# First version of a three-stage, software-pipelined macaron kernel (tree FFN, gated linear recurrence, tree FFN) in raw engine programs with hand-placed semaphores

A Trainium2 kernel in raw Bass, reviewed for correctness before it was run.

## The reference

~~~python
import numpy as np
import jax
import jax.numpy as jnp
def _softmax(x, axis=-1):
    return jax.nn.softmax(x, axis=axis)
def _gelu(x):
    return jax.nn.gelu(x, approximate=True)
def _silu(x):
    return jax.nn.silu(x)
def _sigmoid(x):
    return jax.nn.sigmoid(x)
def _layernorm(x, axis=-1, eps=1e-05):
    m = jnp.mean(x, axis=axis, keepdims=True)
    v = jnp.var(x, axis=axis, keepdims=True)
    return (x - m) / jnp.sqrt(v + eps)
def _scatter_add(tgt, idx, src, axis=0):
    return tgt.at[idx].add(src)
def _segment_sum(src, seg, n):
    return jax.ops.segment_sum(src, seg, n)
kernel_name = 'mk_macaron_d1_jaxref_r2_359466'
def setup_inputs(seed: int=0):
    np.random.seed(seed)
    _w = jnp.asarray
    def _L0_attn_setup():
        import jax, jax.numpy as jnp
        import numpy as np
        DIM = 512
        MULT = 1
        HID = DIM * MULT
        C = 8.0
        key = jax.random.key(seed)
        k_x, k_wa, k_wx, k_lam = jax.random.split(key, 4)
        B, T = (8, 2048)
        x = jax.random.normal(k_x, (B, T, DIM), dtype=jnp.float32)
        std = DIM ** (-0.5)
        Wa = jax.random.normal(k_wa, (HID, DIM), dtype=jnp.float32) * std
        Wx = jax.random.normal(k_wx, (HID, DIM), dtype=jnp.float32) * std
        ba = jnp.zeros((HID,), dtype=jnp.float32)
        bx = jnp.zeros((HID,), dtype=jnp.float32)
        lo = float(np.log(0.9 / 0.1))
        hi = float(np.log(0.999 / 0.001))
        Lam = jax.random.uniform(k_lam, (HID,), dtype=jnp.float32, minval=lo, maxval=hi)
        return {'x': x, 'Wa': Wa, 'Wx': Wx, 'ba': ba, 'bx': bx, 'Lam': Lam}
    _L0_attn_in = _L0_attn_setup()
    def _L0_ffn_setup():
        import jax, jax.numpy as jnp
        import numpy as np
        D_MODEL = 512
        DEPTH = 8
        M = 2 ** DEPTH
        N_INTERNAL = M - 1
        B, T = (8, 2048)
        def _leaf_probs(gate):
            BT = gate.shape[0]
            lp = jnp.ones((BT, M), dtype=gate.dtype)
            for level in range(DEPTH):
                n = 2 ** level
                half = M // (2 * n)
                g = gate[:, n - 1:2 * n - 1]
                f = jnp.stack([1.0 - g, g], axis=-1)
                f = jnp.broadcast_to(f[..., None], (BT, n, 2, half))
                lp = lp * f.reshape(BT, M)
            return lp
        key = jax.random.key(seed)
        ks = jax.random.split(key, 7)
        x = jax.random.normal(ks[0], (B, T, D_MODEL), dtype=jnp.float32)
        Wq = jax.random.normal(ks[1], (D_MODEL, D_MODEL), dtype=jnp.float32) * 0.02
        routers = jax.random.normal(ks[2], (N_INTERNAL, D_MODEL), dtype=jnp.float32) * 0.02
        leaf_keys = jax.random.normal(ks[3], (M, D_MODEL), dtype=jnp.float32) * 0.02
        leaf_values = jax.random.normal(ks[4], (M, D_MODEL), dtype=jnp.float32) * 0.02
        Wout_w = jax.random.normal(ks[5], (D_MODEL, D_MODEL), dtype=jnp.float32) * 0.02
        Wout_b = jax.random.normal(ks[6], (D_MODEL,), dtype=jnp.float32) * 0.02
        return {'x': x, 'Wq': Wq, 'routers': routers, 'leaf_keys': leaf_keys, 'leaf_values': leaf_values, 'Wout_w': Wout_w, 'Wout_b': Wout_b}
    _L0_ffn_in = _L0_ffn_setup()
    _d = {'L0_attn_x': _L0_attn_in['x'], 'L0_attn_Wa': _L0_attn_in['Wa'], 'L0_attn_Wx': _L0_attn_in['Wx'], 'L0_attn_ba': _L0_attn_in['ba'], 'L0_attn_bx': _L0_attn_in['bx'], 'L0_attn_Lam': _L0_attn_in['Lam'], 'L0_ffn_Wq': _L0_ffn_in['Wq'], 'L0_ffn_routers': _L0_ffn_in['routers'], 'L0_ffn_leaf_keys': _L0_ffn_in['leaf_keys'], 'L0_ffn_leaf_values': _L0_ffn_in['leaf_values'], 'L0_ffn_Wout_w': _L0_ffn_in['Wout_w'], 'L0_ffn_Wout_b': _L0_ffn_in['Wout_b']}
    _x0 = _d['L0_attn_x']
    _d['L0_attn_x'] = jax.random.normal(jax.random.fold_in(jax.random.key(seed), 1), (8, 2048, 512), dtype=_x0.dtype)
    del _x0
    return _d
def reference(L0_attn_x, L0_attn_Wa, L0_attn_Wx, L0_attn_ba, L0_attn_bx, L0_attn_Lam, L0_ffn_Wq, L0_ffn_routers, L0_ffn_leaf_keys, L0_ffn_leaf_values, L0_ffn_Wout_w, L0_ffn_Wout_b):
    def _L0_attn_ref(x, Wa, Wx, ba, bx, Lam):
        import jax, jax.numpy as jnp
        import numpy as np
        DIM = 512
        MULT = 1
        HID = DIM * MULT
        C = 8.0
        r = jax.nn.sigmoid(jnp.einsum('btd,dh->bth', x, Wa) + ba)
        i = jax.nn.sigmoid(jnp.einsum('btd,dh->bth', x, Wx) + bx)
        a = jax.nn.sigmoid(Lam)
        at = a * jnp.exp(-r * jnp.log(jnp.asarray(C, x.dtype)))
        bt = jnp.sqrt(1.0 - at * at) * (i * x)
        def combine(e1, e2):
            a1, b1 = e1
            a2, b2 = e2
            return (a2 * a1, a2 * b1 + b2)
        _, y = jax.lax.associative_scan(combine, (at, bt), axis=1)
        return y
    def _L0_ffn_ref(x, Wq, routers, leaf_keys, leaf_values, Wout_w, Wout_b):
        import jax, jax.numpy as jnp
        import numpy as np
        D_MODEL = 512
        DEPTH = 8
        M = 2 ** DEPTH
        N_INTERNAL = M - 1
        B, T = (8, 2048)
        def _leaf_probs(gate):
            BT = gate.shape[0]
            lp = jnp.ones((BT, M), dtype=gate.dtype)
            for level in range(DEPTH):
                n = 2 ** level
                half = M // (2 * n)
                g = gate[:, n - 1:2 * n - 1]
                f = jnp.stack([1.0 - g, g], axis=-1)
                f = jnp.broadcast_to(f[..., None], (BT, n, 2, half))
                lp = lp * f.reshape(BT, M)
            return lp
        Bv, Tv, d = x.shape
        q = jnp.einsum('btd,ed->bte', x, Wq)
        q_flat = q.reshape(Bv * Tv, d)
        gate = jax.nn.sigmoid(q_flat @ routers.T)
        leaf_prob = _leaf_probs(gate)
        ret = (leaf_prob @ leaf_values).reshape(Bv, Tv, d)
        return jnp.einsum('btd,ed->bte', ret, Wout_w) + Wout_b
    x = L0_attn_x
    x = x + 0.5 * _L0_ffn_ref(_layernorm(x, axis=-1), L0_ffn_Wq, L0_ffn_routers, L0_ffn_leaf_keys, L0_ffn_leaf_values, L0_ffn_Wout_w, L0_ffn_Wout_b)
    x = x + _L0_attn_ref(_layernorm(x, axis=-1), L0_attn_Wa, L0_attn_Wx, L0_attn_ba, L0_attn_bx, L0_attn_Lam)
    x = x + 0.5 * _L0_ffn_ref(_layernorm(x, axis=-1), L0_ffn_Wq, L0_ffn_routers, L0_ffn_leaf_keys, L0_ffn_leaf_values, L0_ffn_Wout_w, L0_ffn_Wout_b)
    return x
_drawn_inputs = setup_inputs
def setup_inputs(seed=0):
    import zlib
    import numpy as np
    out = dict(_drawn_inputs(seed))
    spreads = {'L0_attn_ba': (0.0, 0.8), 'L0_attn_bx': (0.0, 0.577)}
    factors = {'L0_attn_Lam': 8.0,
     'L0_ffn_Wq': 8.0,
     'L0_ffn_routers': 8.0,
     'L0_ffn_leaf_values': 8.0,
     'L0_ffn_Wout_w': 8.0,
     'L0_ffn_Wout_b': 2.965}
    for name, (base, spread) in spreads.items():
        noise = np.random.default_rng([zlib.crc32(name.encode()), seed]).standard_normal(out[name].shape)
        drawn = base * np.exp(spread * noise) if base else spread * noise
        out[name] = jnp.asarray(drawn.astype(out[name].dtype))
    for name, factor in factors.items():
        out[name] = (out[name] * factor).astype(out[name].dtype)
    return out
~~~

## The kernel

A first version; none has passed the check yet.

The kernel streams 32 groups of 512 tokens through three overlapped stages: the first FFN on group s, the recurrence gates and scan on group s-1, and the recurrence add, second FFN and store on group s-2. Wq and the routers fold into one matrix and the leaf values, Wout and bias into another. All large products run as fp16 hi/lo pairs scaled by powers of two. PSUM is a ring of 40 jobs over eight banks, where each job waits for the release of the job eight places earlier. Each engine runs four unrolled warm-up steps, a dynamic loop of six trips of four steps, and a static tail.

~~~python
import numpy as np
import concourse.bass as bass
from concourse import mybir
from contextlib import ExitStack
def macaron_kernel(
    nc: bass.Bass,
    x_in: bass.AP,
    w_a: bass.AP,
    w_x: bass.AP,
    b_a: bass.AP,
    b_x: bass.AP,
    lam: bass.AP,
    w_q: bass.AP,
    routers: bass.AP,
    leaf_values: bass.AP,
    w_out: bass.AP,
    b_out: bass.AP,
    out: bass.AP,
):
    fp32, fp16, i32 = mybir.dt.float32, mybir.dt.float16, mybir.dt.int32
    ALU = mybir.AluOpType
    ACT = mybir.ActivationFunctionType
    AX = mybir.AxisListType
    RMAX = bass.bass_isa.ReduceOp.max
    P = 128
    B, T, D = x_in.shape
    NODES = routers.shape[0]
    LEAVES = leaf_values.shape[0]
    HALF = LEAVES // 2
    DEPTH = LEAVES.bit_length() - 1
    KD = D // P
    KL = LEAVES // P
    GT = 512
    TILES = GT // P
    GROUPS = B * T // GT
    PER_SEQ = T // GT
    BANKS = 8
    UNROLL = 4
    FIRST, LOOPS = 4, (GROUPS - 4) // UNROLL - 1
    LAST = FIRST + UNROLL * LOOPS
    assert D == GT and NODES == LEAVES - 1 and KL == 2 and UNROLL % PER_SEQ == 0
    EPS = 1e-5
    LOG_C = float(np.log(8.0))
    XN = 2.0 ** 8
    ROOT = 2.0 ** 7
    HIDDEN_SCALE = ROOT * 2.0 ** (DEPTH - 1)
    TOP = 14
    EXPONENT = 0x7F800000
    ROOT_SCALE = (0.5 / XN) ** 2
    N1_T, Y_T, LOGITS1, N3_T, LEAF1_T, LOGITS3, Y1, LEAF3_T, N2_T = 0, 6, 10, 14, 20, 22, 24, 29, 34
    R_JOB, I_JOB, Y3_JOB = [4, 12, 18, 28], [5, 13, 19, 31], [32, 33, 38, 39]
    JOBS = 40
    Y1_BANK = [(Y1 + t) % BANKS for t in range(TILES)]
    R_BANK, I_BANK, Y3_BANK = ([j % BANKS for j in jobs] for jobs in (R_JOB, I_JOB, Y3_JOB))
    assert JOBS % BANKS == 0
    LOADS = 12
    DVE_SIGN = 1 + (DEPTH - 1)
    DVE_LEAVES = DVE_SIGN + 1
    DVE_SIGN_READ = DVE_LEAVES + 5
    DVE_T1 = DVE_SIGN_READ + 1 + 2 * KD
    DVE_T2 = DVE_T1 + KD
    DVE_PEAK = DVE_T2 + KD + 3 + 8
    x_g = x_in.rearrange("b t d -> (b t) d").rearrange("(g t p) d -> g p t d", t=TILES, p=P)
    out_g = out.rearrange("b t d -> (b t) d").rearrange("(g t p) d -> g p t d", t=TILES, p=P)
    ctx = ExitStack()
    with ctx:
        def sb(name, shape, dt=fp32):
            return ctx.enter_context(nc.sbuf_tensor(name, shape, dt))
        def sem(name):
            return ctx.enter_context(nc.semaphore(name))
        bank = [ctx.enter_context(nc.psum_tensor(f"bank{i}", [P, 512], fp32)) for i in range(BANKS)]
        x_rows = [sb(f"x_rows{i}", [P, TILES, D]) for i in range(2)]
        res = [sb(f"res{i}", [P, TILES, D]) for i in range(UNROLL)]
        norm1 = sb("norm1", [P, TILES, D])
        norm2 = sb("norm2", [P, TILES, D])
        norm3 = sb("norm3", [P, TILES, D])
        n1h, n1l = sb("n1h", [P, KD, GT], fp16), sb("n1l", [P, KD, GT], fp16)
        n3h, n3l = sb("n3h", [P, KD, GT], fp16), sb("n3l", [P, KD, GT], fp16)
        n2h = [sb(f"n2h{i}", [P, KD, GT], fp16) for i in range(2)]
        n2l = [sb(f"n2l{i}", [P, KD, GT], fp16) for i in range(2)]
        n2f = sb("n2f", [P, KD, GT])
        gate1, gate3 = sb("gate1", [P, TILES, LEAVES]), sb("gate3", [P, TILES, LEAVES])
        prob1, prob3 = sb("prob1", [P, TILES, HALF]), sb("prob3", [P, TILES, HALF])
        leaf1, leaf3 = sb("leaf1", [P, TILES, LEAVES]), sb("leaf3", [P, TILES, LEAVES])
        leaf1h, leaf1l = sb("leaf1h", [P, KL, GT], fp16), sb("leaf1l", [P, KL, GT], fp16)
        leaf3h, leaf3l = sb("leaf3h", [P, KL, GT], fp16), sb("leaf3l", [P, KL, GT], fp16)
        tanh_r = [sb(f"tanh_r{i}", [P, GT]) for i in range(2)]
        tanh_i = [sb(f"tanh_i{i}", [P, GT]) for i in range(2)]
        decay = sb("decay", [P, KD, GT])
        root = sb("root", [P, KD, GT])
        state = sb("state", [P, KD, GT])
        carry = sb("carry", [P, KD])
        wah, wal = sb("wah", [P, KD, D], fp16), sb("wal", [P, KD, D], fp16)
        wxh, wxl = sb("wxh", [P, KD, D], fp16), sb("wxl", [P, KD, D], fp16)
        w1h, w1l = sb("w1h", [P, KD, LEAVES], fp16), sb("w1l", [P, KD, LEAVES], fp16)
        w2h, w2l = sb("w2h", [P, KL, D], fp16), sb("w2l", [P, KL, D], fp16)
        ident = sb("ident", [P, P])
        minus_half = sb("minus_half", [P, TILES])
        stats = [sb(f"stats{n}", [P, TILES, nc.vector.BN_STATS_DIM]) for n in (1, 2, 3)]
        moments = [sb(f"moments{n}", [P, TILES, nc.vector.BN_AGGR_DIM]) for n in (1, 2, 3)]
        var_eps = [sb(f"var_eps{n}", [P, TILES]) for n in (1, 2, 3)]
        rstd = [sb(f"rstd{n}", [P, TILES]) for n in (1, 2, 3)]
        neg_mean = [sb(f"neg_mean{n}", [P, TILES]) for n in (1, 2, 3)]
        ba_half, bx_half = sb("ba_half", [P, KD]), sb("bx_half", [P, KD])
        lam_col, log_a = sb("lam_col", [P, KD]), sb("log_a", [P, KD])
        lam_abs, lam_exp, lam_ln = sb("lam_abs", [P, KD]), sb("lam_exp", [P, KD]), sb("lam_ln", [P, KD])
        sign_row, one = sb("sign_row", [1, P]), sb("one", [1, 1])
        sign = sb("sign", [P, 1])
        peak, peak_all, w_scale, w_inv, act_scale = (sb(n, [P, 4]) for n in (
            "peak", "peak_all", "w_scale", "w_inv", "act_scale"))
        W_A, W_X, W_1, W_2 = range(4)
        ffn_scale, root_bias = sb("ffn_scale", [P, 1]), sb("root_bias", [P, 1])
        wq_s, wout_s, wout_t = res[0], res[1], res[2]
        routers_t = res[3][:, 0:2, :].rearrange("p a n -> p (a n)").rearrange("p (k n) -> p k n", k=KD)
        leaves_t = res[3][:, 2:4, :].rearrange("p a n -> p (a n)").rearrange("p (k n) -> p k n", k=KD)
        routers_s = root[:, 0:2, :]
        even_s, odd_s = root[:, 2, :], root[:, 3, :]
        wa_s, wx_s = decay, state
        w1_s = norm3[:, 0:2, :].rearrange("p a n -> p (a n)").rearrange("p (k n) -> p k n", k=KD)
        w2_s = norm3[:, 2:4, :]
        bias_s = norm2[:, 0, :]
        abs_s = n2f
        loaded_w = sem("loaded_w")
        loaded_x = [sem("loaded_x0"), sem("loaded_x1")]
        stored = sem("stored")
        setup_pool, setup_pe, setup_act, weights_ready = map(sem, (
            "setup_pool", "setup_pe", "setup_act", "weights_ready"))
        setup_dve = sem("setup_dve")
        n1_t, n2_t, n3_t = map(sem, ("n1_transposed", "n2_transposed", "n3_transposed"))
        logits1, logits3 = map(sem, ("logits1", "logits3"))
        leaf1_t, leaf3_t = map(sem, ("leaf1_transposed", "leaf3_transposed"))
        ffn1, ffn3 = map(sem, ("ffn1_out", "ffn3_out"))
        r_out, i_out, y_t = map(sem, ("r_preact", "i_preact", "y_transposed"))
        n1_hi, n2_hi, n3_hi = map(sem, ("n1_hi", "n2_hi", "n3_hi"))
        tanh1, tanh3 = map(sem, ("gates1", "gates3"))
        leaf1_hi, leaf3_hi = map(sem, ("leaf1_hi", "leaf3_hi"))
        r_tanh, i_tanh, decayed, squared, rest = map(sem, (
            "r_tanh", "i_tanh", "decayed", "squared", "one_minus_square"))
        rooted = sem("rooted")
        n1_lo, n2_lo, n3_lo = map(sem, ("n1_lo", "n2_lo", "n3_lo"))
        leaf1_lo, leaf3_lo = map(sem, ("leaf1_lo", "leaf3_lo"))
        added1, added2, added3 = map(sem, ("added1", "added2", "added3"))
        stat = [sem(f"stat{n}") for n in (1, 2, 3)]
        moment = [sem(f"moment{n}") for n in (1, 2, 3)]
        tree1, tree3 = sem("tree1"), sem("tree3")
        gated, scaled, scanned = map(sem, ("gated", "scaled", "scanned"))
        carried = sem("carried")
        row_scale = [sem(f"row_scale{n}") for n in (1, 2, 3)]
        normed = [sem(f"normed{n}") for n in (1, 2, 3)]
        TREE = 2 * (DEPTH - 1) + 1
        RELEASES = [None] * JOBS
        for lag, jobs, release in (
                (0, range(N1_T, N1_T + KD), n1_lo), (1, R_JOB, r_tanh), (1, I_JOB, i_tanh),
                (2, range(Y_T, Y_T + TILES), added2), (0, range(LOGITS1, LOGITS1 + 2), tanh1),
                (2, range(N3_T, N3_T + KD), n3_lo), (0, range(LEAF1_T, LEAF1_T + KL), leaf1_lo),
                (2, range(LOGITS3, LOGITS3 + 2), tanh3), (0, range(Y1, Y1 + TILES), added1),
                (2, range(LEAF3_T, LEAF3_T + KL), leaf3_lo), (2, Y3_JOB, added3),
                (0, range(N2_T, N2_T + KD), n2_lo)):
            for k, job in enumerate(jobs):
                assert RELEASES[job] is None
                RELEASES[job] = (lag, release, len(jobs), k)
        block = ctx.enter_context(nc.Block())
        def wait(eng, semaphore, per_group, g, k):
            if isinstance(g, int) and (g < 0 or per_group * g + k <= 0):
                return
            eng.wait_ge(semaphore, per_group * g + k)
        def known(eng):
            eng.wait_ge(weights_ready, 1)
        def steps(eng, emit):
            def at(s):
                emit(s, s % UNROLL, s < GROUPS, 1 <= s <= GROUPS, 2 <= s, s + 1 < GROUPS)
            for s in range(FIRST):
                at(s)
            with eng.Fori(0, LOOPS) as i:
                for k in range(UNROLL):
                    emit(UNROLL * i + (FIRST + k), (FIRST + k) % UNROLL, True, True, True, True)
            for s in range(LAST, GROUPS + 2):
                at(s)
        @block.sync
        def _(sp):
            sp.dma_start(x_rows[0][:, :, :], x_g[0, :, :, :]).then_inc(loaded_x[0], 16)
            sp.dma_start(x_rows[1][:, :, :], x_g[1, :, :, :]).then_inc(loaded_x[1], 16)
            def load(g, parity):
                wait(sp, added1, TILES, g - 2, TILES)
                sp.dma_start(x_rows[parity][:, :, :], x_g[g, :, :, :]).then_inc(loaded_x[parity], 16)
            def store(g, slot):
                for h in range(2):
                    wait(sp, added3, TILES, g, 2 * h + 2)
                    sp.dma_start(out_g[g, :, 2 * h:2 * h + 2, :], res[slot][:, 2 * h:2 * h + 2, :])\
                      .then_inc(stored, 16)
            def step(s, m, a, b, c, n):
                if not isinstance(s, int) or s + 2 < GROUPS:
                    load(s + 2, m % 2)
                if c:
                    store(s - 2, (m - 2) % UNROLL)
            steps(sp, step)
            sp.wait_ge(stored, 32 * GROUPS)
        @block.gpsimd
        def _(pool):
            nc.gpsimd.memset(ident[:, :], 0.0).then_inc(setup_pool, 1)
            nc.gpsimd.memset(minus_half[:, :], -0.5).then_inc(setup_pool, 1)
            pool.wait_ge(setup_pool, 2)
            nc.gpsimd.affine_select(out=ident[:, :], in_=ident[:, :], compare_op=ALU.not_equal, fill=1.0,
                                    base=0, pattern=[[-1, P]], channel_multiplier=1).then_inc(setup_pool, 1)
            pool.wait_ge(setup_dve, DVE_PEAK)
            nc.gpsimd.partition_all_reduce(peak_all[:, :], peak[:, :], P, RMAX).then_inc(setup_pool, 1)
            def normalise(n, rows, g, into, free):
                mv = moments[n]
                wait(pool, moment[n], TILES, g, TILES)
                wait(pool, normed[n], TILES, g, 0)
                known(pool)
                nc.gpsimd.tensor_scalar(var_eps[n][:, :], mv[:, :, 1], XN ** -2, EPS * XN ** -2,
                                        ALU.mult, ALU.add).then_inc(row_scale[n], 1)
                nc.gpsimd.tensor_scalar(neg_mean[n][:, :], mv[:, :, 0], -1.0, 0.0,
                                        ALU.mult, ALU.add).then_inc(row_scale[n], 1)
                wait(pool, row_scale[n], 3, g, 2)
                nc.gpsimd.tensor_tensor(rstd[n][:, :], var_eps[n][:, :], minus_half[:, :],
                                        ALU.pow).then_inc(row_scale[n], 1)
                wait(pool, row_scale[n], 3, g, 3)
                wait(pool, free, KD, g, 0)
                known(pool)
                for t in range(TILES):
                    nc.gpsimd.tensor_scalar(into[:, t, :], rows[:, t, :], neg_mean[n][:, t:t + 1],
                                            rstd[n][:, t:t + 1], ALU.add, ALU.mult).then_inc(normed[n], 1)
            pool.wait_ge(weights_ready, 1)
            normalise(0, x_rows[0], 0, norm1, n1_t)
            def step(s, m, a, b, c, n):
                if c:
                    normalise(2, res[(m - 2) % UNROLL], s - 2, norm3, n3_t)
                if n:
                    normalise(0, x_rows[(m + 1) % 2], s + 1, norm1, n1_t)
                if a:
                    normalise(1, res[m], s, norm2, n2_t)
            steps(pool, step)
        @block.scalar
        def _(act):
            act.dma_start(wa_s[:, :, :], w_a.rearrange("(k p) h -> p k h", p=P)).then_inc(loaded_w, 16)
            act.dma_start(wx_s[:, :, :], w_x.rearrange("(k p) h -> p k h", p=P)).then_inc(loaded_w, 16)
            act.dma_start(routers_s[:, 0, :], routers[0:P, :]).then_inc(loaded_w, 16)
            act.dma_start(routers_s[0:NODES - P, 1, :], routers[P:NODES, :]).then_inc(loaded_w, 16)
            halves = leaf_values.rearrange("(k two) d -> two k d", two=2)
            act.dma_start(even_s, halves[0, :, :]).then_inc(loaded_w, 16)
            act.dma_start(odd_s, halves[1, :, :]).then_inc(loaded_w, 16)
            act.dma_start(wq_s[:, :, :], w_q.rearrange("(k p) d -> p k d", p=P)).then_inc(loaded_w, 16)
            act.dma_start(wout_s[:, :, :], w_out.rearrange("(k p) d -> p k d", p=P)).then_inc(loaded_w, 16)
            act.dma_start(bias_s, b_out.rearrange("(a d) -> a d", a=1).to_broadcast([P, D]))\
               .then_inc(loaded_w, 16)
            with nc.allow_non_contiguous_dma(reason="512 biases by channel, once"):
                for col, vec in ((ba_half, b_a), (bx_half, b_x), (lam_col, lam)):
                    act.dma_start(col[:, :], vec.rearrange("(c p) -> p c", p=P)).then_inc(loaded_w, 16)
            act.wait_ge(loaded_w, 16 * LOADS)
            nc.scalar.activation(lam_abs[:, :], lam_col[:, :], ACT.Abs).then_inc(setup_act, 1)
            act.wait_ge(setup_act, 1)
            nc.scalar.activation(lam_exp[:, :], lam_abs[:, :], ACT.Exp, scale=-1.0).then_inc(setup_act, 1)
            act.wait_ge(setup_act, 2)
            nc.scalar.activation(lam_ln[:, :], lam_exp[:, :], ACT.Ln, bias=1.0).then_inc(setup_act, 1)
            act.wait_ge(weights_ready, 1)
            def split_hi(src_sem, per, base, g, k, hi, hi_sem):
                wait(act, src_sem, per, g, k + 1)
                nc.scalar.activation(hi, bank[(base + k) % BANKS][:, :], ACT.Copy).then_inc(hi_sem, 1)
            def r_gate(g, c):
                wait(act, r_out, KD, g, c + 1)
                wait(act, decayed, KD, g, c - 1)
                nc.scalar.activation(tanh_r[c % 2][:, :], bank[R_BANK[c]][:, :], ACT.Tanh,
                                     bias=ba_half[:, c:c + 1],
                                     scale=act_scale[:, W_A:W_A + 1]).then_inc(r_tanh, 1)
            def r_decay(g, c):
                wait(act, r_tanh, KD, g, c + 1)
                wait(act, scanned, KD, g - 1, c + 1)
                nc.scalar.activation(decay[:, c, :], tanh_r[c % 2][:, :], ACT.Exp,
                                     bias=log_a[:, c:c + 1], scale=-0.5 * LOG_C).then_inc(decayed, 1)
            def r_root(g, c):
                wait(act, decayed, KD, g, c + 1)
                wait(act, scaled, KD, g - 1, c + 1)
                nc.scalar.activation(root[:, c, :], decay[:, c, :], ACT.Square).then_inc(squared, 1)
                wait(act, squared, KD, g, c + 1)
                nc.scalar.activation(root[:, c, :], root[:, c, :], ACT.Relu, scale=-ROOT_SCALE,
                                     bias=root_bias[:, :]).then_inc(rest, 1)
            def i_gate(g, c):
                wait(act, i_out, KD, g, c + 1)
                wait(act, gated, KD, g, c - 1)
                nc.scalar.activation(tanh_i[c % 2][:, :], bank[I_BANK[c]][:, :], ACT.Tanh,
                                     bias=bx_half[:, c:c + 1],
                                     scale=act_scale[:, W_X:W_X + 1]).then_inc(i_tanh, 1)
            def tree_gates(g, j, logits, base, gates, tanhs, tree):
                wait(act, logits, 2, g, j + 1)
                wait(act, tree, TREE, g, 0)
                nc.scalar.activation(gates[:, 2 * j:2 * j + 2, :].rearrange("p t n -> p (t n)"),
                                     bank[(base + j) % BANKS][:, :], ACT.Tanh,
                                     scale=act_scale[:, W_1:W_1 + 1]).then_inc(tanhs, 1)
            def step(s, m, a, b, c, n):
                ga, gb, gc = s, s - 1, s - 2
                if a:
                    wait(act, logits1, 2, ga, 0)
                    for k in range(KD):
                        split_hi(n1_t, KD, N1_T, ga, k, n1h[:, k, :], n1_hi)
                if b:
                    r_gate(gb, 0)
                    i_gate(gb, 0)
                    r_decay(gb, 0)
                    r_root(gb, 0)
                if a:
                    for j in range(2):
                        tree_gates(ga, j, logits1, LOGITS1, gate1, tanh1, tree1)
                if b:
                    r_gate(gb, 1)
                    i_gate(gb, 1)
                    r_decay(gb, 1)
                    r_root(gb, 1)
                if c:
                    wait(act, logits3, 2, gc, 0)
                    for k in range(KD):
                        split_hi(n3_t, KD, N3_T, gc, k, n3h[:, k, :], n3_hi)
                if b:
                    r_gate(gb, 2)
                    i_gate(gb, 2)
                    r_decay(gb, 2)
                    r_root(gb, 2)
                if a:
                    wait(act, ffn1, TILES, ga, 0)
                    for k in range(KL):
                        split_hi(leaf1_t, KL, LEAF1_T, ga, k, leaf1h[:, k, :], leaf1_hi)
                if c:
                    for j in range(2):
                        tree_gates(gc, j, logits3, LOGITS3, gate3, tanh3, tree3)
                if b:
                    r_gate(gb, 3)
                    r_decay(gb, 3)
                    r_root(gb, 3)
                if c:
                    wait(act, ffn3, TILES, gc, 0)
                    for k in range(KL):
                        split_hi(leaf3_t, KL, LEAF3_T, gc, k, leaf3h[:, k, :], leaf3_hi)
                if b:
                    i_gate(gb, 3)
                    wait(act, rest, KD, gb, KD)
                    nc.scalar.activation(root[:, :, :], root[:, :, :], ACT.Sqrt).then_inc(rooted, 1)
                if a:
                    wait(act, gated, KD, gb, KD)
                    wait(act, i_out, KD, ga - 2, KD)
                    for k in range(KD):
                        wait(act, n2_t, KD, ga, k + 1)
                        nc.scalar.activation(n2f[:, k, :], bank[(N2_T + k) % BANKS][:, :], ACT.Copy)
                        nc.scalar.activation(n2h[m % 2][:, k, :], bank[(N2_T + k) % BANKS][:, :],
                                             ACT.Copy).then_inc(n2_hi, 1)
            steps(act, step)
        @block.vector
        def _(dve):
            done = [0]
            def link(ins):
                done[0] += 1
                ins.then_inc(setup_dve, 1)
                dve.wait_ge(setup_dve, done[0])
            nc.vector.memset(one[:, :], 1.0)
            nc.vector.memset(root_bias[:, :], ROOT_SCALE)
            link(nc.vector.memset(sign_row[:, :], 1.0))
            for bit in range(DEPTH - 1):
                left = sign_row[0:1, :].rearrange("o (h two l) -> o h two l", two=2, l=2 ** bit)[:, :, 0, :]
                link(nc.vector.tensor_scalar(left, left, -1.0, None, ALU.mult))
            assert done[0] == DVE_SIGN
            dve.wait_ge(loaded_w, 16 * LOADS)
            link(nc.vector.tensor_tensor(odd_s, odd_s, even_s, ALU.subtract))
            assert done[0] == DVE_LEAVES
            link(nc.vector.tensor_scalar(ba_half[:, :], ba_half[:, :], 0.5, None, ALU.mult))
            link(nc.vector.tensor_scalar(bx_half[:, :], bx_half[:, :], 0.5, None, ALU.mult))
            dve.wait_ge(setup_act, 3)
            link(nc.vector.scalar_tensor_tensor(log_a[:, :], lam_col[:, :], 0.0, lam_ln[:, :],
                                                ALU.min, ALU.subtract))
            link(nc.vector.tensor_scalar(log_a[:, :], log_a[:, :], -0.5 * LOG_C, None, ALU.add))
            dve.wait_ge(setup_pe, 1)
            link(nc.vector.tensor_copy(sign[:, :], bank[0][:, 0:1]))
            dve.wait_ge(setup_pe, 2)
            link(nc.vector.memset(routers_t[:, :, NODES:LEAVES], 0.0))
            for k in range(KD):
                link(nc.vector.tensor_copy(routers_t[:, k, 0:NODES], bank[k][:, 0:NODES]))
                link(nc.vector.tensor_copy(leaves_t[:, k, :], bank[KD + k][:, 0:LEAVES]))
            assert done[0] == DVE_T1
            dve.wait_ge(setup_pe, 3)
            for k in range(KD):
                link(nc.vector.tensor_copy(wout_t[:, k, :], bank[k][:, :]))
            assert done[0] == DVE_T2
            dve.wait_ge(setup_pe, 4)
            for k in range(KD):
                link(nc.vector.tensor_copy(w1_s[:, k, :], bank[KD + k][:, 0:LEAVES]))
            dve.wait_ge(setup_pe, 5)
            link(nc.vector.tensor_tensor(w2_s[:, 0, :], bank[0][:, :], bias_s, ALU.add))
            link(nc.vector.tensor_scalar(w2_s[:, 0, :], w2_s[:, 0, :], sign[:, :], 2.0, ALU.mult, ALU.mult))
            link(nc.vector.tensor_scalar(w2_s[:, 1, :], bank[1][:, :], sign[:, :], None, ALU.mult))
            whole = {W_A: (wa_s[:, :, :], wah[:, :, :], wal[:, :, :]),
                     W_X: (wx_s[:, :, :], wxh[:, :, :], wxl[:, :, :]),
                     W_1: (w1_s, w1h[:, :, :], w1l[:, :, :]),
                     W_2: (w2_s, w2h[:, :, :], w2l[:, :, :])}
            for j, (w, _, _) in whole.items():
                a_, n_ = w.shape[1], w.shape[2]
                size = abs_s[:, :, :].rearrange("p a n -> p (a n)")[:, 0:a_ * n_]
                size = size.rearrange("p (a n) -> p a n", a=a_)
                link(nc.vector.scalar_tensor_tensor(size, w, -1.0, w, ALU.mult, ALU.max))
                link(nc.vector.reduce_max(peak[:, j:j + 1], size, AX.XY))
            assert done[0] == DVE_PEAK
            dve.wait_ge(setup_pool, 4)
            link(nc.vector.tensor_scalar(peak_all[:, :], peak_all[:, :], 2.0 ** -96, 2.0 ** 96,
                                         ALU.max, ALU.min))
            link(nc.vector.tensor_scalar(w_inv[:, :].bitcast(i32), peak_all[:, :].bitcast(i32),
                                         EXPONENT, None, ALU.bitwise_and))
            link(nc.vector.tensor_scalar(w_scale[:, :].bitcast(i32), w_inv[:, :].bitcast(i32),
                                         EXPONENT, None, ALU.bitwise_xor))
            link(nc.vector.tensor_scalar(w_scale[:, :], w_scale[:, :], 2.0 ** (TOP - 1), None, ALU.mult))
            link(nc.vector.tensor_scalar(w_inv[:, :], w_inv[:, :], 2.0 ** -TOP, None, ALU.mult))
            link(nc.vector.tensor_scalar(act_scale[:, :], w_inv[:, :], 0.5 / XN, None, ALU.mult))
            link(nc.vector.tensor_scalar(ffn_scale[:, :], w_inv[:, W_2:W_2 + 1],
                                         0.5 / (2.0 * HIDDEN_SCALE), None, ALU.mult))
            for j, (w, hi, lo) in whole.items():
                link(nc.vector.tensor_scalar(hi, w, w_scale[:, j:j + 1], None, ALU.mult))
                for k in range(w.shape[1]):
                    link(nc.vector.scalar_tensor_tensor(lo[:, k, :], w[:, k, :], w_scale[:, j:j + 1],
                                                        hi[:, k, :], ALU.mult, ALU.subtract))
            nc.vector.memset(carry[:, :], 0.0).then_inc(weights_ready, 1)
            def split_lo(hi_sem, per, base, g, k, hi, lo, lo_sem):
                wait(dve, hi_sem, per, g, k + 1)
                nc.vector.tensor_tensor(lo, bank[(base + k) % BANKS][:, :], hi, ALU.subtract)\
                  .then_inc(lo_sem, 1)
            def row_stats(n, g, t, rows):
                nc.vector.bn_stats(stats[n][:, t, :], rows[:, t, :]).then_inc(stat[n], 1)
            def row_moments(n, g):
                wait(dve, normed[n], TILES, g, 0)
                wait(dve, stat[n], TILES, g, TILES)
                known(dve)
                for t in range(TILES):
                    nc.vector.bn_aggr(moments[n][:, t, :], stats[n][:, t, :]).then_inc(moment[n], 1)
            def add_and_stats(n, g, base, ffn, added, rows_in, rows, scale):
                for t in range(TILES):
                    wait(dve, ffn, TILES, g, t + 1)
                    src = bank[(base + t) % BANKS][:, :]
                    if scale is None:
                        nc.vector.tensor_tensor(rows[:, t, :], src, rows_in[:, t, :], ALU.add).then_inc(added, 1)
                    else:
                        nc.vector.scalar_tensor_tensor(rows[:, t, :], src, scale, rows_in[:, t, :],
                                                       ALU.mult, ALU.add).then_inc(added, 1)
                    if t:
                        wait(dve, added, TILES, g, t)
                        row_stats(n, g, t - 1, rows)
                wait(dve, added, TILES, g, TILES)
                row_stats(n, g, TILES - 1, rows)
                row_moments(n, g)
            def tree(g, gates, probs, leaf, tanhs, tree_sem, leaf_t):
                wait(dve, tanhs, 2, g, 2)
                count = 0
                for level in range(DEPTH - 1):
                    n = 2 ** level
                    t = gates[:, :, n - 1:2 * n - 1]
                    if level:
                        wait(dve, tree_sem, TREE, g, count)
                    if level == DEPTH - 2:
                        wait(dve, leaf_t, KL, g, 0)
                        under = leaf[:, :, 0:HALF]
                    else:
                        under = probs[:, :, 2 * n:4 * n]
                    under = under.rearrange("p t (n two) -> p t n two", two=2)
                    for side, sign_of in ((1, 1.0), (0, -1.0)):
                        if level == 0:
                            nc.vector.tensor_scalar(under[:, :, :, side], t, sign_of, ROOT, ALU.add, ALU.mult)\
                              .then_inc(tree_sem, 1)
                        else:
                            nc.vector.scalar_tensor_tensor(under[:, :, :, side], t, sign_of,
                                                           probs[:, :, n:2 * n], ALU.add, ALU.mult)\
                              .then_inc(tree_sem, 1)
                        count += 1
                wait(dve, tree_sem, TREE, g, count)
                nc.vector.scalar_tensor_tensor(leaf[:, :, HALF:LEAVES], gates[:, :, HALF - 1:NODES], 1.0,
                                               leaf[:, :, 0:HALF], ALU.add, ALU.mult).then_inc(tree_sem, 1)
            def gate_input(g, c):
                wait(dve, i_tanh, KD, g, c + 1)
                if c == 0:
                    wait(dve, y_t, TILES, g, 0)
                nc.vector.scalar_tensor_tensor(state[:, c, :], tanh_i[c % 2][:, :], 1.0, n2f[:, c, :],
                                               ALU.add, ALU.mult).then_inc(gated, 1)
            def scan(g, first):
                wait(dve, rooted, 1, g, 1)
                for c in range(KD):
                    wait(dve, gated, KD, g, c + 1)
                    nc.vector.tensor_tensor(state[:, c, :], state[:, c, :], root[:, c, :], ALU.mult)\
                      .then_inc(scaled, 1)
                if not first:
                    wait(dve, carried, 1, g, 0)
                for c in range(KD):
                    wait(dve, scaled, KD, g, c + 1)
                    nc.vector.tensor_tensor_scan(state[:, c, :], decay[:, c, :], state[:, c, :],
                                                 0.0 if first else carry[:, c:c + 1],
                                                 ALU.mult, ALU.add).then_inc(scanned, 1)
                wait(dve, scanned, KD, g, KD)
                nc.vector.tensor_copy(carry[:, :], state[:, :, GT - 1]).then_inc(carried, 1)
            def finish(g, rows, tiles):
                for t in tiles:
                    wait(dve, ffn3, TILES, g, t + 1)
                    nc.vector.scalar_tensor_tensor(rows[:, t, :], bank[Y3_BANK[t]][:, :], ffn_scale[:, :],
                                                   rows[:, t, :], ALU.mult, ALU.add).then_inc(added3, 1)
            def input_stats(g, parity):
                if isinstance(g, int):
                    dve.wait_ge(loaded_x[parity], 16 * (g // 2 + 1))
                else:
                    dve.wait_ge(loaded_x[parity], 8 * (g - parity) + 16)
                for t in range(TILES):
                    row_stats(0, g, t, x_rows[parity])
                row_moments(0, g)
            input_stats(0, 0)
            def step(s, m, a, b, c, n):
                ga, gb, gc = s, s - 1, s - 2
                rows_a, rows_c = res[m], res[(m - 2) % UNROLL]
                if a:
                    wait(dve, logits1, 2, ga, 0)
                    for k in range(KD):
                        split_lo(n1_hi, KD, N1_T, ga, k, n1h[:, k, :], n1l[:, k, :], n1_lo)
                if b:
                    gate_input(gb, 0)
                if c:
                    add_and_stats(2, gc, Y_T, y_t, added2, rows_c, rows_c, None)
                if a:
                    tree(ga, gate1, prob1, leaf1, tanh1, tree1, leaf1_t)
                if b:
                    gate_input(gb, 1)
                if c:
                    wait(dve, logits3, 2, gc, 0)
                    for k in range(KD):
                        split_lo(n3_hi, KD, N3_T, gc, k, n3h[:, k, :], n3l[:, k, :], n3_lo)
                if n:
                    input_stats(s + 1, (m + 1) % 2)
                if b:
                    gate_input(gb, 2)
                if a:
                    wait(dve, ffn1, TILES, ga, 0)
                    for k in range(KL):
                        split_lo(leaf1_hi, KL, LEAF1_T, ga, k, leaf1h[:, k, :], leaf1l[:, k, :], leaf1_lo)
                if c:
                    tree(gc, gate3, prob3, leaf3, tanh3, tree3, leaf3_t)
                if a:
                    wait(dve, stored, 32, s - 3, 0)
                    add_and_stats(1, ga, Y1, ffn1, added1, x_rows[m % 2], rows_a, ffn_scale[:, :])
                if c:
                    wait(dve, ffn3, TILES, gc, 0)
                    for k in range(KL):
                        split_lo(leaf3_hi, KL, LEAF3_T, gc, k, leaf3h[:, k, :], leaf3l[:, k, :], leaf3_lo)
                if b:
                    gate_input(gb, 3)
                if c:
                    finish(gc, rows_c, (0, 1))
                if a:
                    wait(dve, i_out, KD, ga - 2, KD)
                    for k in range(KD):
                        split_lo(n2_hi, KD, N2_T, ga, k, n2h[m % 2][:, k, :], n2l[m % 2][:, k, :], n2_lo)
                if b:
                    scan(gb, (m - 1) % PER_SEQ == 0)
                if c:
                    finish(gc, rows_c, (2, 3))
            steps(dve, step)
        @block.tensor
        def _(pe):
            pe.wait_ge(setup_dve, DVE_SIGN)
            pe.wait_ge(loaded_w, 16 * LOADS)
            nc.tensor.matmul(bank[0][:, 0:1], sign_row[:, :], one[:, :], start=True, stop=True)\
              .then_inc(setup_pe, 1)
            pe.wait_ge(setup_pool, 3)
            pe.wait_ge(setup_dve, DVE_SIGN_READ)
            for k in range(KD):
                ch = slice(k * P, k * P + P)
                nc.tensor.transpose(bank[k][:, 0:P], routers_s[:, 0, ch], ident[:, :])
                nc.tensor.transpose(bank[k][:, P:NODES], routers_s[0:NODES - P, 1, ch],
                                    ident[0:NODES - P, 0:NODES - P])
                nc.tensor.transpose(bank[KD + k][:, 0:P], even_s[:, ch], ident[:, :])
                last = nc.tensor.transpose(bank[KD + k][:, P:LEAVES], odd_s[:, ch], ident[:, :])
            last.then_inc(setup_pe, 1)
            pe.wait_ge(setup_dve, DVE_T1)
            for k in range(KD):
                for j in range(KD):
                    last = nc.tensor.transpose(bank[k][:, j * P:j * P + P], wout_s[:, j, k * P:k * P + P],
                                               ident[:, :])
            last.then_inc(setup_pe, 1)
            for j in range(KD):
                for k in range(KD):
                    last = nc.tensor.matmul(bank[KD + j][:, 0:LEAVES], wq_s[:, k, j * P:j * P + P],
                                            routers_t[:, k, :], start=(k == 0), stop=(k == KD - 1))
            last.then_inc(setup_pe, 1)
            pe.wait_ge(setup_dve, DVE_T2)
            for j in range(KL):
                for k in range(KD):
                    last = nc.tensor.matmul(bank[j][:, :], leaves_t[:, k, j * P:j * P + P],
                                            wout_t[:, k, :], start=(k == 0), stop=(k == KD - 1))
            last.then_inc(setup_pe, 1)
            pe.wait_ge(weights_ready, 1)
            def products(out_, early, late, lo_ready):
                n = len(early) + len(late)
                last = None
                for q, (l, r) in enumerate(early + late):
                    if q == len(early):
                        lo_ready()
                    last = nc.tensor.matmul(out_, l, r, start=(q == 0), stop=(q == n - 1))
                return last
            def transposes_to_channels(g, base, rows, ready, done_sem, free):
                for k in range(KD):
                    free(k)
                    if k == 0:
                        wait(pe, ready, TILES, g, TILES)
                    for t in range(TILES):
                        last = nc.tensor.transpose(bank[(base + k) % BANKS][:, t * P:t * P + P],
                                                   rows[:, t, k * P:k * P + P], ident[:, :])
                    last.then_inc(done_sem, 1)
            def tree_logits(g, base, nh, nl, hi, lo, done_sem, free):
                for j in range(2):
                    free(j)
                    wait(pe, hi, KD, g, KD)
                    for h in range(2):
                        tok = slice((2 * j + h) * P, (2 * j + h + 1) * P)
                        last = products(
                            bank[(base + j) % BANKS][:, h * LEAVES:(h + 1) * LEAVES],
                            [(nh[:, k, tok], w[:, k, :]) for k in range(KD) for w in (w1h, w1l)],
                            [(nl[:, k, tok], w1h[:, k, :]) for k in range(KD)],
                            lambda: wait(pe, lo, KD, g, KD))
                    last.then_inc(done_sem, 1)
            def leaf_transposes(g, base, leaf, tree_sem, done_sem, free):
                for k in range(KL):
                    free(k)
                    wait(pe, tree_sem, TREE, g, TREE - 1 + k)
                    for t in range(TILES):
                        last = nc.tensor.transpose(bank[(base + k) % BANKS][:, t * P:t * P + P],
                                                   leaf[:, t, k * P:k * P + P], ident[:, :])
                    last.then_inc(done_sem, 1)
            def ffn_out(g, banks, lh, ll, hi, lo, done_sem, tiles, free):
                for t in tiles:
                    free(t)
                    wait(pe, hi, KL, g, KL)
                    tok = slice(t * P, t * P + P)
                    products(bank[banks[t]][:, :],
                             [(lh[:, k, tok], w[:, k, :]) for k in range(KL) for w in (w2h, w2l)],
                             [(ll[:, k, tok], w2h[:, k, :]) for k in range(KL)],
                             lambda: wait(pe, lo, KL, g, KL)).then_inc(done_sem, 1)
            def gate(g, par, c, banks, wh, wl, done_sem, free):
                free()
                wait(pe, n2_hi, KD, g, KD)
                ch = slice(c * P, c * P + P)
                nh, nl = n2h[par], n2l[par]
                products(bank[banks[c]][:, :],
                         [(w[:, k, ch], nh[:, k, :]) for k in range(KD) for w in (wh, wl)],
                         [(wh[:, k, ch], nl[:, k, :]) for k in range(KD)],
                         lambda: wait(pe, n2_lo, KD, g, KD)).then_inc(done_sem, 1)
            def y_transposes(g, free):
                for t in range(TILES):
                    free(t)
                    if t == 0:
                        wait(pe, scanned, KD, g, KD)
                    for c in range(KD):
                        last = nc.tensor.transpose(bank[(Y_T + t) % BANKS][:, c * P:c * P + P],
                                                   state[:, c, t * P:t * P + P], ident[:, :])
                    last.then_inc(y_t, 1)
            def step(s, m, a, b, c, n):
                ga, gb, gc = s, s - 1, s - 2
                def free(job):
                    before, step_ = job - BANKS, s
                    while True:
                        if before < 0:
                            before, step_ = before + JOBS, step_ - 1
                        role, release, per, k = RELEASES[before]
                        g = step_ - role
                        if not isinstance(g, int) or 0 <= g < GROUPS:
                            wait(pe, release, per, g, k + 1)
                            return
                        if step_ < 0:
                            return
                        before -= BANKS
                def gates_r(k):
                    gate(gb, (m - 1) % 2, k, R_BANK, wah, wal, r_out, lambda: free(R_JOB[k]))
                def gates_i(k):
                    gate(gb, (m - 1) % 2, k, I_BANK, wxh, wxl, i_out, lambda: free(I_JOB[k]))
                if a:
                    transposes_to_channels(ga, N1_T, norm1, normed[0], n1_t, lambda k: free(N1_T + k))
                if b:
                    gates_r(0)
                    gates_i(0)
                if c:
                    y_transposes(gc, lambda t: free(Y_T + t))
                if a:
                    tree_logits(ga, LOGITS1, n1h, n1l, n1_hi, n1_lo, logits1, lambda j: free(LOGITS1 + j))
                if b:
                    gates_r(1)
                    gates_i(1)
                if c:
                    transposes_to_channels(gc, N3_T, norm3, normed[2], n3_t, lambda k: free(N3_T + k))
                if b:
                    gates_r(2)
                    gates_i(2)
                if a:
                    leaf_transposes(ga, LEAF1_T, leaf1, tree1, leaf1_t, lambda k: free(LEAF1_T + k))
                if c:
                    tree_logits(gc, LOGITS3, n3h, n3l, n3_hi, n3_lo, logits3, lambda j: free(LOGITS3 + j))
                if a:
                    ffn_out(ga, Y1_BANK, leaf1h, leaf1l, leaf1_hi, leaf1_lo, ffn1, range(TILES),
                            lambda t: free(Y1 + t))
                if b:
                    gates_r(3)
                if c:
                    leaf_transposes(gc, LEAF3_T, leaf3, tree3, leaf3_t, lambda k: free(LEAF3_T + k))
                if b:
                    gates_i(3)
                if c:
                    ffn_out(gc, Y3_BANK, leaf3h, leaf3l, leaf3_hi, leaf3_lo, ffn3, (0, 1),
                            lambda t: free(Y3_JOB[t]))
                if a:
                    transposes_to_channels(ga, N2_T, norm2, normed[1], n2_t, lambda k: free(N2_T + k))
                if c:
                    ffn_out(gc, Y3_BANK, leaf3h, leaf3l, leaf3_hi, leaf3_lo, ffn3, (2, 3),
                            lambda t: free(Y3_JOB[t]))
            steps(pe, step)
_INS = ['L0_attn_x', 'L0_attn_Wa', 'L0_attn_Wx', 'L0_attn_ba', 'L0_attn_bx', 'L0_attn_Lam',
        'L0_ffn_Wq', 'L0_ffn_routers', 'L0_ffn_leaf_values', 'L0_ffn_Wout_w', 'L0_ffn_Wout_b']
def kernel(**inputs):
    import concourse.bacc as bacc
    from concourse.bass_utils import run_bass_kernel_spmd
    nc = bacc.Bacc("TRN2", target_bir_lowering=False, num_devices=1)
    arrays, args = {}, []
    for name in _INS:
        a = np.ascontiguousarray(inputs[name])
        arrays[f"in_{name}"] = a
        args.append(nc.dram_tensor(f"in_{name}", a.shape, mybir.dt.from_np(a.dtype), kind="ExternalInput").ap())
    x = arrays["in_L0_attn_x"]
    args.append(nc.dram_tensor("out_x", x.shape, mybir.dt.from_np(x.dtype), kind="ExternalOutput").ap())
    macaron_kernel(nc, *args)
    r = run_bass_kernel_spmd(nc, [arrays], core_ids=[0])
    return r.results[0]["out_x"]
~~~

## The check

The check is the build for the chip, then a run in the instruction-level simulator with its race detector on. The run must end, and the outputs must be finite and agree with the reference within bounds. The ways it can end:

A. it passes
B. a data race: two accesses to the same memory (SBUF, PSUM or DRAM) that nothing orders, a PSUM bank conflict among them
C. a semaphore race: a wait that different increments can meet, or an increment or clear that is not ordered with a wait and can change what the wait sees
D. deadlock or hang: instructions wait on each other for ever, whether the build finds the cycle, the simulator stops, or the run times out
E. NaN or inf turns up in an output or on the way
F. wrong values: finite, but they differ from the reference by more than the check allows
G. a read of memory that was never written or still holds another tile's data, or an access out of bounds
H. the build refuses the kernel: no space, an operand or instruction that the hardware rules do not allow, or a check of the builder such as low-precision accumulation
I. the chip stops the program with an error

## The review, before the run

**PSUM ring.** The PE order matches the job numbers 0 to 39, and `RELEASES` fills all forty entries. `free(job)` waits on the last reader of the same bank. For split banks that is the DVE `lo` step, which itself waits for the ACT `hi` step. In warm-up and tail, `free` walks back past jobs that do not exist. Setup banks are guarded by `DVE_SIGN_READ`, `DVE_T1`, `DVE_T2` and `weights_ready`. The two logits halves in a bank run one after the other, so the second `start` clears no open sum. Safe.

**Deadlock.** Walking one steady step across PE, ACT, DVE, Pool and SP, each wait points to an earlier item of the step or to an earlier step. For example, `y_transposes` needs `n1_lo` of this step (first DVE item) and `scanned` of the last. N2_T needs `normed[1]`, which follows `added1`. Steps 0, 1, 32 and 33 also close.

**Counts.** `TREE` is 15, matching 14 + 1 increments. `LOADS` is 12. The DVE setup marks are 8, 9, 14, 23, 27 and 42. `row_scale` is 3 per group. All agree.

**Buffer reuse.**
- `n2f` is guarded by `gated`, and `n2h`/`n2l` by `i_out` of group s-2.
- `state` is guarded by `y_t`, `decay` by `scanned`, `root` by `scaled`, and the tanh pairs by `decayed`/`gated`.
- `stats` has no direct wait, but `n1_hi`, `n2_hi` and `n3_hi` order its reuse transitively.
- `x_rows` is reloaded only after `added1`. Each parity has its own semaphore, with one load in flight on each.

**Layout and numerics.** The heap indices, the alternating sign, the factor 2 on even leaves and the bias folded into them are consistent. Hidden values peak at 2^15, inside fp16. Exponent masking gives `w_scale = 2^14 / 2^e`. The decay and root algebra matches the reference. Column 255 is zeroed and never used. No unwritten read was found.

**Space.** About 203,000 bytes per partition, below roughly 208 KiB. About sixty semaphores.

**Least trusted: `stored`.** Each group issues two stores on SP, both `.then_inc(stored, 16)`, and SP never waits for completion before issuing the next group's stores. DVE protects the reuse of `res[m]` with `wait(dve, stored, 32, s - 3, 0)`.

At s = 4 this is `stored >= 32`, meant to say that group 0 has left `res[0]`. Group 1's stores are released by `added3` during step 3, before DVE reaches this wait. Four increments of 16 can therefore be outstanding: two from group 0 and two from group 1. Any two of them, or a mix of partial increments, reach 32.

No other wait forces group 0 to finish first. In steady state, groups s-4 and s-3 always overlap this way, since only groups up to s-5 are known complete when s-3 is issued.

The Trainium skill, "DMA: Bandwidth & Descriptors", says that DMAs from one issuer do not complete in order. It also says that a semaphore shared by two in-flight DMAs can reach the first one's threshold early, so each in-flight slot needs its own. `loaded_x` follows that rule and `stored` does not. If the wait passes early, `added1` overwrites `res[m]` while its old contents are still being stored. Real timing probably hides it, but an ordering-based race detector should object. One store semaphore per `res` slot would close it.

The remaining doubt is whether the detector treats one issuer's DMAs as ordered. The builder's acceptance of `partition_all_reduce`, GpSimd `pow` and register-valued waits also cannot be settled from the text.

A 0.28, B 0.08, C 0.45, D 0.04, E 0.02, F 0.04, G 0.02, H 0.06, I 0.01

Forecast: C

## The result

The version failed with a semaphore race.

~~~text
SemaphoreRace: DVE (I-4616) waits for semaphore $103 stored >= 896, which can be met by SP (I-208) (incremented it to 880), SP (I-210) (incremented it to 896) and also by SP (I-212) (incremented it to 912), SP (I-214) (incremented it to 928): on hardware the wait may pass after either.
~~~

## The repair

A later version passed the same check. Against the failing version:

~~~diff
--- before.py
+++ after.py
@@ -122,10 +122,10 @@
         abs_s = n2f
         loaded_w = sem("loaded_w")
         loaded_x = [sem("loaded_x0"), sem("loaded_x1")]
-        stored = sem("stored")
+        stored = [sem(f"stored{i}") for i in range(UNROLL)]
         setup_pool, setup_pe, setup_act, weights_ready = map(sem, (
             "setup_pool", "setup_pe", "setup_act", "weights_ready"))
-        setup_dve = sem("setup_dve")
+        setup_dve, passed = sem("setup_dve"), sem("waits_passed")
         n1_t, n2_t, n3_t = map(sem, ("n1_transposed", "n2_transposed", "n3_transposed"))
         logits1, logits3 = map(sem, ("logits1", "logits3"))
         leaf1_t, leaf3_t = map(sem, ("leaf1_transposed", "leaf3_transposed"))
@@ -164,8 +164,8 @@
             if isinstance(g, int) and (g < 0 or per_group * g + k <= 0):
                 return
             eng.wait_ge(semaphore, per_group * g + k)
-        def known(eng):
-            eng.wait_ge(weights_ready, 1)
+        def pass_waits(eng):
+            eng.sem_inc(passed, 1)
         def steps(eng, emit):
             def at(s):
                 emit(s, s % UNROLL, s < GROUPS, 1 <= s <= GROUPS, 2 <= s, s + 1 < GROUPS)
@@ -187,14 +187,15 @@
                 for h in range(2):
                     wait(sp, added3, TILES, g, 2 * h + 2)
                     sp.dma_start(out_g[g, :, 2 * h:2 * h + 2, :], res[slot][:, 2 * h:2 * h + 2, :])\
-                      .then_inc(stored, 16)
+                      .then_inc(stored[slot], 16)
             def step(s, m, a, b, c, n):
                 if not isinstance(s, int) or s + 2 < GROUPS:
                     load(s + 2, m % 2)
                 if c:
                     store(s - 2, (m - 2) % UNROLL)
             steps(sp, step)
-            sp.wait_ge(stored, 32 * GROUPS)
+            for slot in range(UNROLL):
+                sp.wait_ge(stored[slot], 32 * (GROUPS // UNROLL))
         @block.gpsimd
         def _(pool):
             nc.gpsimd.memset(ident[:, :], 0.0).then_inc(setup_pool, 1)
@@ -208,7 +209,7 @@
                 mv = moments[n]
                 wait(pool, moment[n], TILES, g, TILES)
                 wait(pool, normed[n], TILES, g, 0)
-                known(pool)
+                pass_waits(pool)
                 nc.gpsimd.tensor_scalar(var_eps[n][:, :], mv[:, :, 1], XN ** -2, EPS * XN ** -2,
                                         ALU.mult, ALU.add).then_inc(row_scale[n], 1)
                 nc.gpsimd.tensor_scalar(neg_mean[n][:, :], mv[:, :, 0], -1.0, 0.0,
@@ -218,7 +219,7 @@
                                         ALU.pow).then_inc(row_scale[n], 1)
                 wait(pool, row_scale[n], 3, g, 3)
                 wait(pool, free, KD, g, 0)
-                known(pool)
+                pass_waits(pool)
                 for t in range(TILES):
                     nc.gpsimd.tensor_scalar(into[:, t, :], rows[:, t, :], neg_mean[n][:, t:t + 1],
                                             rstd[n][:, t:t + 1], ALU.add, ALU.mult).then_inc(normed[n], 1)
@@ -424,7 +425,7 @@
             def row_moments(n, g):
                 wait(dve, normed[n], TILES, g, 0)
                 wait(dve, stat[n], TILES, g, TILES)
-                known(dve)
+                pass_waits(dve)
                 for t in range(TILES):
                     nc.vector.bn_aggr(moments[n][:, t, :], stats[n][:, t, :]).then_inc(moment[n], 1)
             def add_and_stats(n, g, base, ffn, added, rows_in, rows, scale):
@@ -533,7 +534,7 @@
                 if c:
                     tree(gc, gate3, prob3, leaf3, tanh3, tree3, leaf3_t)
                 if a:
-                    wait(dve, stored, 32, s - 3, 0)
+                    wait(dve, stored[m], 32 // UNROLL, s - m, 0)
                     add_and_stats(1, ga, Y1, ffn1, added1, x_rows[m % 2], rows_a, ffn_scale[:, :])
                 if c:
                     wait(dve, ffn3, TILES, gc, 0)
~~~

## Why

**The fault.** Every store signals one semaphore: `store` issues two DMAs per group, each with `.then_inc(stored, 16)`. Before DVE writes the first FFN's rows into `res[m]`, it runs `wait(dve, stored, 32, s - 3, 0)`. That wait is meant to say that the previous user of the slot, group s-4, has left it.

**The arithmetic of the message.** `GROUPS` is 32, `LOOPS` is 6 and `LAST` is 28, so steps 28 to 33 are the static tail. The value 896 is 32 × 28, so s - 3 = 28 and s = 31. There m is 3, and the last group stored from `res[3]` is group 27.

Groups 0 to 26 contribute 864. Group 27's halves raise the count to 880 and 896, which are I-208 and I-210. Group 28's halves raise it to 912 and 928, which are I-212 and I-214.

SP issues group 27's stores in its step 29 and group 28's in step 30, with no wait on `stored` between them. Group 28's stores need only `added3` of group 28, which DVE finishes in its step 30, before the wait of step 31. All four DMAs can be in flight when DVE waits. The 32 counts above 864 can then come partly from group 28, while group 27 is still being read out of `res[3]`.

**Why step 31.** By the `stored` waits alone, the same pair of groups, s-4 and s-3, can be outstanding from s = 4 on. Yet the tool names s = 31, and not step 30, whose stores also lie in the tail.

One difference stands in the code. At step s, `input_stats(s + 1, ...)` runs earlier on DVE than the `stored` wait. It waits for load(s+1), which SP issued in its step s-1, after the stores of group s-4. That load and those stores cover 128 partitions on one queue, so by the DMA page's rule that a semaphore write follows all earlier writes of its engine, the full load count implies group s-4 has landed.

At s = 31, `n` is false and no such load exists. The last one, load(31), was issued before group 27's stores. This fits the report, but the detector's rules are not shown, and an explanation by simulated timing is not excluded.

**The repair.** The lines that cure it are the list `stored = [sem(f"stored{i}") ...]`, the increment on `stored[slot]`, and `wait(dve, stored[m], 32 // UNROLL, s - m, 0)`. At s = 31 the wait becomes `stored[3]` >= 8 × 28 = 224. That is seven groups of 32: groups 3, 7, 11, 15, 19, 23 and 27.

The next increments of `stored[3]` belong to group 31, whose stores come after this wait, because they need `added3` of group 31. So 224 can be met only when both halves of group 27 have finished. This is a true ordering, not a silenced check. SP's final loop over the slots, 256 each, follows from the split.

Replacing `known` by `pass_waits`, with the new `passed` semaphore, changes no store and no wait on `stored`. No printed line waits on `passed`. Only the first failure is shown, so whether that change was needed for another complaint is not settled.

## On a chip

It could do harm: if group 28's partial completions fill the count, DVE overwrites `res[3]` while group 27 is still being stored, and wrong rows reach the output. This rests on the Trainium skill's "DMA: Bandwidth & Descriptors", which reports two in-flight DMAs on one semaphore meeting a wait before the first has fully landed. The long gap between the store and the overwrite probably makes it unlikely, and no chip run is shown.

## The review in hindsight

The review named the right semaphore, wait and letter. The deciding step was counting outstanding increments at the wait: "Four increments of 16 can therefore be outstanding", set against the contrast that `loaded_x` has one load in flight per semaphore while `stored` does not. It also proposed one semaphore per `res` slot, which is what the repair does.

The flaw is the example. "No other wait forces group 0 to finish first" was assumed at s = 4 without following DVE's own earlier waits. In that step `input_stats` waits for load(5), which SP issued after group 0's stores on the same queue, with all 128 partitions on both. By the skill's per-engine ordering rule this probably does cover group 0.

Reading where `n` turns false, `s + 1 < GROUPS`, would have singled out step 31 as the one step whose `stored` wait has no such load before it. "In steady state, groups s-4 and s-3 always overlap this way" is true of what the shared count allows, but it does not show that the slot is unprotected in those steps.

## What to carry to other kernels

When several DMAs signal one semaphore with no wait on it between them, list at each wait every increment that may be issued before the wait passes and is not yet known complete; if more are outstanding than the wait needs, the count does not tell which DMA finished. Give each reused buffer slot its own semaphore, and check that its next increments can only come after the wait has passed. Check the tail of a pipeline separately: a load wait that orders things in the steady state may be absent in the last steps.
